# Width of the zero-padded moving operand in the tap and group-sum matmuls, with tidying of the pooled buffer

A Trainium2 kernel in raw Bass, reviewed for correctness before it was run.

## The reference

~~~python
import numpy as np
import jax
import jax.numpy as jnp
def _softmax(x, axis=-1):
    return jax.nn.softmax(x, axis=axis)
def _gelu(x):
    return jax.nn.gelu(x, approximate=True)
def _silu(x):
    return jax.nn.silu(x)
def _sigmoid(x):
    return jax.nn.sigmoid(x)
def _layernorm(x, axis=-1, eps=1e-5):
    m = jnp.mean(x, axis=axis, keepdims=True)
    v = jnp.var(x, axis=axis, keepdims=True)
    return (x - m) / jnp.sqrt(v + eps)
def _scatter_add(tgt, idx, src, axis=0):
    return tgt.at[idx].add(src)
def _segment_sum(src, seg, n):
    return jax.ops.segment_sum(src, seg, n)
kernel_name = 'mk_conv_preact_d2_conv_nchw1024_40ef30'
def setup_inputs(seed: int = 0):
    np.random.seed(seed)
    _w = jnp.asarray
    def _rec_inputs():
        import jax
        import jax.numpy as jnp
        _gk = jax.random.key(seed)
        x = -7.109e-05 + 0.9999 * jax.random.normal(jax.random.fold_in(_gk, 1), (16, 1024, 64, 64), jnp.float32)
        return x
    x = _rec_inputs()
    def _L0_conv_setup():
        import jax, jax.numpy as jnp
        import numpy as np
        CH = 1024
        HEADS = 8
        RED = 4
        PH, PW = (16, 16)
        DPH = max(CH // RED // HEADS, 1)
        TD = DPH * HEADS
        EPS_NORM = 1e-12
        EPS_BN = 1e-05
        def _l2norm(t):
            n = jnp.sqrt(jnp.sum(t * t, axis=-1, keepdims=True))
            return t / jnp.maximum(n, EPS_NORM)
        key = jax.random.key(seed)
        ks = jax.random.split(key, 6)
        b, h, w = (16, 64, 64)
        x = jax.random.normal(ks[0], (b, CH, h, w), dtype=jnp.float32)
        w_qkv = jax.random.normal(ks[1], (3 * TD, CH), dtype=jnp.float32) * (1.0 / np.sqrt(CH))
        temperature = jnp.ones((HEADS, 1, 1), dtype=jnp.float32)
        w_proj = jax.random.normal(ks[2], (CH, TD), dtype=jnp.float32) * (1.0 / np.sqrt(TD))
        bn_gamma = jnp.ones((CH,), dtype=jnp.float32)
        bn_beta = jnp.zeros((CH,), dtype=jnp.float32)
        return {'x': x, 'w_qkv': w_qkv, 'temperature': temperature, 'w_proj': w_proj, 'bn_gamma': bn_gamma, 'bn_beta': bn_beta}
    _L0_conv_all = _L0_conv_setup()
    _L0_conv_in = {k: v for k, v in _L0_conv_all.items() if k in ('w_qkv', 'temperature', 'w_proj', 'bn_gamma', 'bn_beta', )}
    del _L0_conv_all
    def _L1_conv_setup():
        import jax, jax.numpy as jnp
        import numpy as np
        from jax import lax
        GROUPS = 32
        EPS = 1e-05
        def _bilinear_resize(img, oh, ow):
            H, W = (img.shape[-2], img.shape[-1])
            def idx(n_in, n_out):
                x = (jnp.arange(n_out, dtype=jnp.float32) + 0.5) * (n_in / n_out) - 0.5
                x = jnp.clip(x, 0.0, n_in - 1)
                i0 = jnp.floor(x).astype(jnp.int32)
                i1 = jnp.minimum(i0 + 1, n_in - 1)
                return (i0, i1, x - i0)
            r0, r1, tr = idx(H, oh)
            c0, c1, tc = idx(W, ow)
            top = img[..., r0, :]
            bot = img[..., r1, :]
            row = top + (bot - top) * tr[:, None]
            left = row[..., c0]
            right = row[..., c1]
            return left + (right - left) * tc
        key = jax.random.key(seed)
        ks = jax.random.split(key, 12)
        b, c, h, w = (8, 1024, 64, 64)
        cg = c // GROUPS
        s = 1.0 / np.sqrt(cg)
        inp = {'x': jax.random.normal(ks[0], (b, c, h, w), jnp.float32), 'w1': jax.random.normal(ks[1], (cg, cg), jnp.float32) * s, 'b1': jax.random.normal(ks[2], (cg,), jnp.float32) * 0.01, 'gn_gamma': jnp.ones((cg,), jnp.float32), 'gn_beta': jnp.zeros((cg,), jnp.float32), 'w_dw': jax.random.normal(ks[3], (cg, 1, 3, 3), jnp.float32) * (1.0 / 3.0), 'b_dw': jax.random.normal(ks[4], (cg,), jnp.float32) * 0.01, 'w_pw': jax.random.normal(ks[5], (cg, cg), jnp.float32) * s, 'b_pw': jax.random.normal(ks[6], (cg,), jnp.float32) * 0.01, 'w_fp': jax.random.normal(ks[7], (cg, cg), jnp.float32) * s, 'b_fp': jax.random.normal(ks[8], (cg,), jnp.float32) * 0.01}
        return inp
    _L1_conv_all = _L1_conv_setup()
    _L1_conv_in = {k: v for k, v in _L1_conv_all.items() if k in ('w1', 'b1', 'gn_gamma', 'gn_beta', 'w_dw', 'b_dw', 'w_pw', 'b_pw', 'w_fp', 'b_fp', )}
    del _L1_conv_all
    return {
        "x": x,
        "L0_conv_w_qkv": _L0_conv_in["w_qkv"],
        "L0_conv_temperature": _L0_conv_in["temperature"],
        "L0_conv_w_proj": _L0_conv_in["w_proj"],
        "L0_conv_bn_gamma": _L0_conv_in["bn_gamma"],
        "L0_conv_bn_beta": _L0_conv_in["bn_beta"],
        "L1_conv_w1": _L1_conv_in["w1"],
        "L1_conv_b1": _L1_conv_in["b1"],
        "L1_conv_gn_gamma": _L1_conv_in["gn_gamma"],
        "L1_conv_gn_beta": _L1_conv_in["gn_beta"],
        "L1_conv_w_dw": _L1_conv_in["w_dw"],
        "L1_conv_b_dw": _L1_conv_in["b_dw"],
        "L1_conv_w_pw": _L1_conv_in["w_pw"],
        "L1_conv_b_pw": _L1_conv_in["b_pw"],
        "L1_conv_w_fp": _L1_conv_in["w_fp"],
        "L1_conv_b_fp": _L1_conv_in["b_fp"],
    }
def reference(x, L0_conv_w_qkv, L0_conv_temperature, L0_conv_w_proj, L0_conv_bn_gamma, L0_conv_bn_beta, L1_conv_w1, L1_conv_b1, L1_conv_gn_gamma, L1_conv_gn_beta, L1_conv_w_dw, L1_conv_b_dw, L1_conv_w_pw, L1_conv_b_pw, L1_conv_w_fp, L1_conv_b_fp):
    import jax
    import jax.numpy as jnp
    def _L0_conv_ref(x, w_qkv, temperature, w_proj, bn_gamma, bn_beta):
        import jax, jax.numpy as jnp
        import numpy as np
        CH = 1024
        HEADS = 8
        RED = 4
        PH, PW = (16, 16)
        DPH = max(CH // RED // HEADS, 1)
        TD = DPH * HEADS
        EPS_NORM = 1e-12
        EPS_BN = 1e-05
        def _l2norm(t):
            n = jnp.sqrt(jnp.sum(t * t, axis=-1, keepdims=True))
            return t / jnp.maximum(n, EPS_NORM)
        b, c, h, w = x.shape
        fh, fw = (h // PH, w // PW)
        xr = x.reshape(b, c, PH, fh, PW, fw).mean(axis=(3, 5))
        qkv = jnp.einsum('ochw->ohwc', jnp.zeros((1, 1, 1, 1)))
        qkv = jnp.einsum('bchw,oc->bohw', xr, w_qkv)
        q, k, v = jnp.split(qkv, 3, axis=1)
        L = PH * PW
        def to_heads(t):
            return t.reshape(b, HEADS, DPH, L).transpose(0, 1, 3, 2)
        q, k, v = (to_heads(q), to_heads(k), to_heads(v))
        q = _l2norm(q)
        k = _l2norm(k)
        attn = jnp.einsum('bhld,bhmd->bhlm', q, k) * temperature
        attn = jax.nn.softmax(attn, axis=-1)
        out = jnp.einsum('bhlm,bhmd->bhld', attn, v)
        out = out.transpose(0, 1, 3, 2).reshape(b, TD, PH, PW)
        out = jax.image.resize(out, (b, TD, h, w), method='bilinear')
        out = jnp.einsum('bchw,oc->bohw', out, w_proj)
        mean = out.mean(axis=(0, 2, 3), keepdims=True)
        var = out.var(axis=(0, 2, 3), keepdims=True)
        out = (out - mean) * jax.lax.rsqrt(var + EPS_BN)
        out = out * bn_gamma[None, :, None, None] + bn_beta[None, :, None, None]
        return out
    def _L1_conv_ref(x, w1, b1, gn_gamma, gn_beta, w_dw, b_dw, w_pw, b_pw, w_fp, b_fp):
        import jax, jax.numpy as jnp
        import numpy as np
        from jax import lax
        GROUPS = 32
        EPS = 1e-05
        def _bilinear_resize(img, oh, ow):
            H, W = (img.shape[-2], img.shape[-1])
            def idx(n_in, n_out):
                x = (jnp.arange(n_out, dtype=jnp.float32) + 0.5) * (n_in / n_out) - 0.5
                x = jnp.clip(x, 0.0, n_in - 1)
                i0 = jnp.floor(x).astype(jnp.int32)
                i1 = jnp.minimum(i0 + 1, n_in - 1)
                return (i0, i1, x - i0)
            r0, r1, tr = idx(H, oh)
            c0, c1, tc = idx(W, ow)
            top = img[..., r0, :]
            bot = img[..., r1, :]
            row = top + (bot - top) * tr[:, None]
            left = row[..., c0]
            right = row[..., c1]
            return left + (right - left) * tc
        b, c, h, w = x.shape
        cg = c // GROUPS
        bg = b * GROUPS
        gx = x.reshape(bg, cg, h, w)
        x_h = gx.mean(axis=3, keepdims=True)
        x_w = gx.mean(axis=2, keepdims=True)
        cat = jnp.concatenate([x_h, jnp.transpose(x_w, (0, 1, 3, 2))], axis=2)
        hw = jnp.einsum('oc,bcln->boln', w1, cat) + b1[None, :, None, None]
        xh_g, xw_g = (hw[:, :, :h], hw[:, :, h:])
        gated = gx * jax.nn.sigmoid(xh_g) * jax.nn.sigmoid(jnp.transpose(xw_g, (0, 1, 3, 2)))
        mu = gated.mean(axis=(-2, -1), keepdims=True)
        var = gated.var(axis=(-2, -1), keepdims=True)
        x1 = (gated - mu) / jnp.sqrt(var + EPS) * gn_gamma[None, :, None, None] + gn_beta[None, :, None, None]
        dw = lax.conv_general_dilated(gx, w_dw, window_strides=(1, 1), padding=((1, 1), (1, 1)), feature_group_count=cg, dimension_numbers=('NCHW', 'OIHW', 'NCHW'))
        dw = dw + b_dw[None, :, None, None]
        x2 = jnp.einsum('oc,bchw->bohw', w_pw, dw) + b_pw[None, :, None, None]
        freq_mag = jnp.abs(jnp.fft.rfft2(gx, norm='ortho'))
        fm = freq_mag.mean(axis=-1)
        fmap = _bilinear_resize(fm, h, w)
        freq_feat = fmap[:, None] * w_fp.sum(axis=1)[None, :, None, None] + b_fp[None, :, None, None]
        s1 = jax.nn.softmax(x1.mean(axis=(-2, -1)), axis=-1)
        s2 = jax.nn.softmax(x2.mean(axis=(-2, -1)), axis=-1)
        wts = jnp.einsum('bc,bchw->bhw', s1, x2) + jnp.einsum('bc,bchw->bhw', s2, x1)
        weights = wts[:, None] + freq_feat
        return (gx * jax.nn.sigmoid(weights)).reshape(b, c, h, w)
    def _gn(v, G=32, eps=1e-5):
        B_, C_, H_, W_ = v.shape
        g = v.reshape(B_, G, C_ // G, H_, W_)
        m = jnp.mean(g, axis=(2, 3, 4), keepdims=True)
        s = jnp.var(g, axis=(2, 3, 4), keepdims=True)
        return ((g - m) / jnp.sqrt(s + eps)).reshape(v.shape)
    def _ln_c(v, eps=1e-6):
        m = jnp.mean(v, axis=1, keepdims=True)
        s = jnp.var(v, axis=1, keepdims=True)
        return (v - m) / jnp.sqrt(s + eps)
    def _ln_t(v, eps=1e-5):
        m = jnp.mean(v, axis=-1, keepdims=True)
        s = jnp.var(v, axis=-1, keepdims=True)
        return (v - m) / jnp.sqrt(s + eps)
    def _to_tokens(v):
        B_, C_, H_, W_ = v.shape
        return v.reshape(B_, C_, H_ * W_).transpose(0, 2, 1)
    def _from_tokens(t, like):
        B_, C_, H_, W_ = like.shape
        return t.transpose(0, 2, 1).reshape(B_, C_, H_, W_)
    x = x + _L0_conv_ref(_gn(x), L0_conv_w_qkv, L0_conv_temperature, L0_conv_w_proj, L0_conv_bn_gamma, L0_conv_bn_beta)
    x = x + _L1_conv_ref(_gn(x), L1_conv_w1, L1_conv_b1, L1_conv_gn_gamma, L1_conv_gn_beta, L1_conv_w_dw, L1_conv_b_dw, L1_conv_w_pw, L1_conv_b_pw, L1_conv_w_fp, L1_conv_b_fp)
    return x
_drawn_inputs = setup_inputs
def setup_inputs(seed=0):
    import zlib
    import numpy as np
    out = dict(_drawn_inputs(seed))
    spreads = {'L0_conv_temperature': (1.0, 0.6),
     'L0_conv_bn_gamma': (1.0, 0.2),
     'L0_conv_bn_beta': (0.0, 0.1),
     'L1_conv_gn_gamma': (1.0, 0.6),
     'L1_conv_gn_beta': (0.0, 0.8)}
    factors = {'L1_conv_w1': 8.0,
     'L1_conv_b1': 64.0,
     'L1_conv_w_dw': 2.899,
     'L1_conv_b_dw': 56.426,
     'L1_conv_w_pw': 3.28,
     'L1_conv_b_pw': 64.0,
     'L1_conv_b_fp': 61.87}
    for name, (base, spread) in spreads.items():
        noise = np.random.default_rng([zlib.crc32(name.encode()), seed]).standard_normal(out[name].shape)
        drawn = base * np.exp(spread * noise) if base else spread * noise
        out[name] = jnp.asarray(drawn.astype(out[name].dtype))
    for name, factor in factors.items():
        out[name] = (out[name] * factor).astype(out[name].dtype)
    return out
~~~

## The kernel before

This version passed the check below.

Parts that the change does not touch are left out, as marked.

~~~python
import math
from contextlib import ExitStack
import numpy as np
import concourse.bass as bass
from concourse import mybir
F32 = mybir.dt.float32
BF16 = mybir.dt.bfloat16
ALU = mybir.AluOpType
ACT = mybir.ActivationFunctionType
AX = mybir.AxisListType
B, CH, H, W = 16, 1024, 64, 64
PIX = H * W
P = 128
TPB = CH // P
NT = B * TPB
GC = 32
NG = P // GC
HEADS, DPH = 8, 32
TD = HEADS * DPH
PH = PW = 16
LOW = PH * PW
EPS = 1e-5
KW = W // 2 + 1
HH = H // 2
PARTS = 3
ARG_ROWS = PARTS * NG * (1 + PARTS)
def constants():
# ... lines 28 to 30 left out
    cos, sin = np.cos(ang) / 8, np.sin(ang) / 8
    fh = np.concatenate([cos[:, :33], sin[:, 1:32]], axis=1)
    c["dft_h"] = np.kron(np.eye(2), fh)
    wc = np.zeros((2, 64, 2, 2, 32))
# ... lines 35 to 44 left out
    for i in range(64):
# ... lines 46 to 49 left out
        ures[i % 2, i1, i // 2] += x - i0
    c["resize"] = np.concatenate([np.einsum("gk,ci->gcik", np.eye(NG), ures[a] / KW).reshape(P, P)
                                   for a in range(2)], axis=1)
    shifts = []
    for dh in (-1, 0, 1):
        for dw in (-1, 0, 1):
            for d in (-1, 0, 1):
# ... lines 57 to 63 left out
                if m.any():
                    shifts.append(m.reshape(P, P))
    c["shifts"] = np.concatenate(shifts, axis=1)
    up = np.zeros((64, 16))
    for o in range(64):
# ... lines 69 to 72 left out
    wr = np.array([[7, 1], [5, 3], [3, 5], [1, 7]]) / 8.0
    u = np.einsum("dr,ws->rsdw", wr, up).reshape(2, 1, 16, 256)
    c["upsample"] = np.broadcast_to(u.transpose(1, 0, 2, 3), (3, 2, 16, 256)).reshape(96, 256)
    g = up.T @ up
    kk = np.kron(g, g)
    c["up_gram"] = np.concatenate([kk[:P], kk[P:]], axis=1)
    c["ident"] = np.eye(P)
    c["group_ones"] = np.kron(np.eye(NG), np.ones((GC, GC)))
    c["group_sel"] = np.kron(np.eye(NG), np.ones((GC, 1)))
    c["group_cols"] = np.tile(np.kron(np.eye(NG), np.ones((GC, 1))), (1, HH))
    c["chan_sel"] = np.tile(np.eye(GC), (NG, 1))
    return {"c_" + n: np.ascontiguousarray(a, dtype=np.float32) for n, a in c.items()}
ARG_BANKS = [0, 1, 2, 3, 5, 4, 0, 1]
SCORE_BANKS = [6, 3]
EARLY = 4
STREAM = 96
TAP_FILLS = [(0, 11), (11, 11), (22, 10)]
SHIFT_PLAN = [(kh * 3 + kw, d) for kh in range(3) for kw in range(3) for d in (-1, 0, 1)
              if any(0 <= ho + (kh - 1) - 2 * d < 2 for ho in range(2))]
class Steps:
    def __init__(self, sem, names):
        self.sem, self.names, self.pos = sem, names, 0
    def done(self, name):
        assert self.names[self.pos] == name, (self.names[self.pos], name)
        self.pos = (self.pos + 1) % len(self.names)
        return self.sem
    def at(self, i, name):
        return i * len(self.names) + self.names.index(name) + 1
def begun(i):
    return not isinstance(i, int) or i >= 0
def build(nc, a, out):
# ... lines 104 to 106 left out
    low3 = nc.dram_tensor("low3", [NT, 3, 18 * PW, P], BF16, kind="Internal").ap()
    turn = nc.dram_tensor("turn", [2, P, PIX], F32, kind="Internal").ap()
    map_turn = nc.dram_tensor("map_turn", [2, HH, NG, PARTS, P], BF16, kind="Internal").ap()
    with ctx:
        def sb(name, cols, dt=F32, parts=P):
            return ctx.enter_context(nc.sbuf_tensor(name, [parts, cols], dt))
        def sem(name):
            return ctx.enter_context(nc.semaphore(name))
        def steps(name, names):
            return Steps(sem(name), names)
        bank = [ctx.enter_context(nc.psum_tensor(f"bank{k}", [P, 512], F32)) for k in range(8)]
        ident = sb("ident", P)
        gones = sb("group_ones", P)
        gsel = sb("group_sel", NG)
        gcols = sb("group_cols", P)
        csel = sb("chan_sel", GC)
        dft_h = sb("dft_h", P)
        dft_w = sb("dft_w", 3 * P)
        spread = sb("spread", P)
        resize_half = sb("resize_half", 4 * P, F32, 64)
        resize = sb("resize", 2 * P)
        shifts = sb("shifts", len(SHIFT_PLAN) * P)
        upmat = sb("upmat", 256, BF16, 96)
        w1bd = sb("w1bd", P)
        wpbd = sb("wpbd", P)
        wptbd = sb("wptbd", P)
        colw = sb("colw", 16)
        B1, GAMMA, BETA, BDW, BPW, BFP = range(6)
        wdw = sb("wdw", 9)
        taps = sb("taps", STREAM)
        half = sb("half", 2)
        argw = sb("argw", P, BF16, ARG_ROWS)
        fpw = sb("fpw", 4, BF16)
        argw_t = sb("argw_t", ARG_ROWS)
        wts0 = sb("wts0", 1)
        beta_row = sb("beta_row", GC)
        cw = sb("cw", 64)
        consts = [(ident, "c_ident"), (gones, "c_group_ones"), (gsel, "c_group_sel"), (csel, "c_chan_sel"), (gcols, "c_group_cols"),
                  (dft_h, "c_dft_h"), (dft_w, "c_dft_w"),
                  (spread, "c_spread"), (resize, "c_resize"), (shifts, "c_shifts")]
        ARENA = 46000
        arena = sb("arena", ARENA)
        at = [0]
        def carve(cols, dt=F32, parts=P):
            n = cols if dt == F32 else cols // 2
            v = arena[0:parts, at[0]:at[0] + n]
            at[0] += n
            assert at[0] <= ARENA, at[0]
            return v if dt == F32 else v.bitcast(BF16)
        XR = 4
        oall = carve(2 * B * LOW).rearrange("p (o b l) -> p o b l", o=2, b=B)
        gram = carve(2 * LOW).rearrange("p (k l) -> p k l", k=2)
        wp = carve(2 * CH).rearrange("p (o c) -> p o c", o=2)
        cov = carve(2 * TD).rearrange("p (o d) -> p o d", o=2)
        mark = at[0]
        xr = [carve(PIX) for _ in range(XR)]
        wq = carve(TPB * 3 * TD).rearrange("p (t o) -> p t o", t=TPB)
        pooled = [carve(TPB * LOW).rearrange("p (t l) -> p t l", t=TPB) for _ in range(1)] * 2
        xn = carve(TPB * LOW).rearrange("p (t l) -> p t l", t=TPB)
        st = carve(2 * TPB)
        gn = carve(8 * TPB)
        tempc = carve(2)
        qk = carve(4 * LOW).rearrange("p (o l) -> p o l", o=4)
        qk2 = carve(4 * LOW).rearrange("p (o l) -> p o l", o=4)
        vt = carve(2 * TD).rearrange("p (m d) -> p m d", m=2)
        prob = carve(2 * LOW).rearrange("p (l m) -> p l m", l=2)
        probT = carve(2 * LOW).rearrange("p (m l) -> p m l", m=2)
        hc = carve(8)
        oT = carve(2 * TD).rearrange("p (l d) -> p l d", l=2)
        ko = carve(2 * TD).rearrange("p (l d) -> p l d", l=2)
        junk1 = carve(PIX, BF16)
        at[0] = mark
        omean = carve(2)
        zw = carve(2 * CH).rearrange("p (o c) -> p o c", o=2)
        wm = carve(2 * CH).rearrange("p (o c) -> p o c", o=2)
        bmean, bvar, bgam, bbet = carve(CH), carve(CH), carve(CH), carve(CH)
        ob = carve(2 * LOW).rearrange("p (o l) -> p o l", o=2)
        ylow = [carve(CH) for _ in range(2)]
        part = [[carve(CH, BF16) for _ in range(3)] for _ in range(2)]
        ones = carve(P)
        at[0] = 0
        XS = carve(PIX)
        X = [carve(PIX) for _ in range(2)]
        YS = [carve(17 * P, BF16, 96).rearrange("p (i c) -> p i c", i=17) for _ in range(2)]
        GT = carve(PIX)
        G2 = carve(PIX)
        AH = carve(PIX)
        MAG = carve(2048)
        SQ = [carve(512) for _ in range(2)]
        SIG = [carve(1024) for _ in range(4)]
        TR = carve(2048)
        JUNK = carve(PIX, BF16)
        TP = carve(9 * NG * 34).rearrange("p (t h g) -> p t h g", t=9, g=NG)
        TG = carve(NG * HH)
        ROWS = carve(PIX, BF16, ARG_ROWS)
        RC = carve(P)
        CATS = [carve(P) for _ in range(2)]
        FRL = carve(GC)
        EDGE = carve(6)
        POWER = carve(1)
        SHW = [carve(P) for _ in range(2)]
        PAR = [carve(32) for _ in range(2)]
        SM = carve(64)
        FR = carve(32)
        ALG = carve(STREAM)
        EO = carve(P)
        ALT = [carve(64) for _ in range(2)]
        ALTT = carve(P, F32, 64)
        SQN = carve(64)
        NYM = carve(64)
        FM = carve(P, F32, 64)
        MAP = carve(2 * PARTS * P, BF16).rearrange("p (m s x) -> p m s x", m=2, s=PARTS)
        REST = [carve(P) for _ in range(2)]
        cst = sem("consts_landed")
        upl = sem("upmat_landed")
        zeroed = sem("tables_zeroed")
        blocks = sem("blocks_landed")
        xl = [sem(f"x_slot{k}_landed") for k in range(XR)]
        vector_setup = steps("vector_setup", ["wfp", "sel", "hi", "hif", "r1", "mid", "midf", "lo", "selw0", "selw1", "selw2", "max", "rsum", "s1", "p", "wp9", "taps", "c0", "c1", "wts0", "argw", "half0", "half1"])
        scalar_setup = steps("scalar_setup", ["exprow", "expcol"])
        tensor_setup = steps("tensor_setup", ["argw", "p", "const"])
        vector_pool = steps("vector_pool", ["pool", "sum"])
        scalar_squares = steps("scalar_squares", ["sq"])
        tensor_imagestats = steps("tensor_imagestats", ["stats"])
        vector_imagestats = steps("vector_imagestats", ["mean", "msq", "var0", "var", "rstd", "r16", "shift"]
                      + [f"xn{t}" for t in range(TPB)])
        scalar_imagestats = steps("scalar_imagestats", ["std"])
        tensor_qkv = steps("tensor_qkv", ["qk", "v", "norms"])
# ... lines 235 to 255 left out
        YL = [sem(f"low_slot{k}_landed") for k in range(2)]
# ... lines 257 to 285 left out
        N_CONST = len(consts) + 7 + 8
        @block.sync
        def _(sp):
# ... lines 289 to 302 left out
            sp.wait_ge(zeroed, 1)
            for g in range(NG):
                s = slice(g * GC, g * GC + GC)
                sp.dma_start(w1bd[s, s], a["w1_t"]).then_inc(blocks, 16)
                sp.dma_start(wpbd[s, s], a["w_pw"]).then_inc(blocks, 16)
                sp.dma_start(wptbd[s, s], a["w_pw_t"]).then_inc(blocks, 16)
            def load1(b, s):
                n = b * TPB + s - XR
                if begun(n):
                    sp.wait_ge(scalar_squares.sem, scalar_squares.at(n, "sq"))
                    sp.wait_ge(vector_pool.sem, vector_pool.at(n, "pool"))
                sp.dma_start(xr[s % XR], x_tiles[b * TPB + s]).then_inc(xl[s % XR], 16)
            for s in range(TPB):
# ... lines 316 to 368 left out
            def map_in(i, m):
                sp.wait_ge(map_stored, 16 * (2 * i + 1 + m))
                if m == 0 and begun(i - 1):
                    sp.wait_ge(tensor_back.sem, tensor_back.at(i - 1, "arg7"))
                n = PARTS * NG
                for j in range((1, PARTS)[m]):
                    r = n * (m + j)
# ... lines 376 to 448 left out
        def _(act):
# ... lines 450 to 453 left out
            def square1(b, s):
# ... lines 455 to 458 left out
                if begun(b * TPB + s - 1):
                    act.wait_ge(scalar_squares.sem, scalar_squares.at(b * TPB + s - 1, "sq"))
                act.activation(junk1, xr[s % XR], ACT.Square, accum_out=st[:, TPB + s:TPB + s + 1]).then_inc(scalar_squares.done("sq"), 1)
            def image1(b):
                act.wait_ge(vector_imagestats.sem, vector_imagestats.at(b, "var"))
                act.activation(gn[:, 24:32], gn[:, 16:24], ACT.Sqrt).then_inc(scalar_imagestats.done("std"), 1)
            def lengths1(b):
                act.wait_ge(vector_qkv.sem, vector_qkv.at(b, "copy"))
# ... lines 467 to 471 left out
            def head1(n, h):
                act.wait_ge(vector_head.sem, vector_head.at(n, "max"))
                for l in range(2):
                    act.activation(prob[:, l, :], bank[SCORE_BANKS[h % 2]][:, l * LOW:(l + 1) * LOW], ACT.Exp, bias=hc[:, l:l + 1],
                                   accum_out=hc[:, 2 + l:3 + l]).then_inc(scalar_head.done(f"exp{l}"), 1)
            def next_tiles(b):
# ... lines 478 to 512 left out
            def gate_stats(i):
                act.wait_ge(vector_gate.sem, vector_gate.at(i, "gated"))
                act.wait_ge(scalar_front.sem, scalar_front.at(i, "sq"))
                act.activation(JUNK, GT, ACT.Square, accum_out=SM[:, 1:2]).then_inc(scalar_gate.done("sq"), 1)
            def gate_softmax(i):
                act.wait_ge(vector_gate.sem, vector_gate.at(i, "max"))
# ... lines 519 to 521 left out
            def taps2(i):
                for k, (c0, n) in enumerate(TAP_FILLS):
                    act.wait_ge(tensor_taps.sem, tensor_taps.at(i, f"t{k}"))
                    if k == 0:
                        if begun(i - 1):
                            act.wait_ge(tensor_back.sem, tensor_back.at(i - 1, "wmap"))
                    act.activation(TP[:, :, 1 + c0:1 + c0 + n, :],
                                   bank[4 + k % 2][:, 0:36 * n].rearrange("p (c t g) -> p t c g", t=9, g=NG),
                                   ACT.Copy).then_inc(scalar_taps.done(f"t{k}"), 1)
                    if k == 1:
# ... lines 532 to 618 left out
        def _(dve):
            dve.wait_ge(cst, 16 * N_CONST)
            dve.memset(taps[:, :], 0.0).then_inc(vector_taps_zero.done("zero"), 1)
            dve.memset(cov, 0.0).then_inc(vector_cov_zero.done("zero"), 1)
            dve.tensor_reduce(cw[:, 32:33], cw[:, 0:32], axis=AX.X, op=ALU.add).then_inc(vector_setup.done("wfp"), 1)
            dve.wait_ge(vector_setup.sem, vector_setup.at(0, "wfp"))
            by_group = gsel[:, :].unsqueeze(2).to_broadcast([P, NG, PARTS])
            aw = argw_t[:, :].rearrange("p (j g s) -> p j g s", j=1 + PARTS, s=PARTS)
            dve.tensor_copy(aw[:, 0], by_group).then_inc(vector_setup.done("sel"), 1)
# ... lines 628 to 637 left out
            for j in range(PARTS):
                dve.tensor_scalar(aw[:, 1 + j], by_group, cw[:, 44 + j:45 + j], None,
                                  ALU.mult).then_inc(vector_setup.done(f"selw{j}"), 1)
            dve.tensor_reduce(cw[:, 33:34], beta_row[:, :], axis=AX.X, op=ALU.max,
                              negate=True).then_inc(vector_setup.done("max"), 1)
            dve.wait_ge(scalar_setup.sem, scalar_setup.at(0, "expcol"))
# ... lines 644 to 651 left out
            dve.wait_ge(vector_taps_zero.sem, vector_taps_zero.at(0, "zero"))
            dve.tensor_tensor(taps[:, 0:36].rearrange("p (t g) -> p t g", g=NG),
                              cw[:, 52:61].unsqueeze(2).to_broadcast([P, 9, NG]),
                              gsel[:, :].unsqueeze(1).to_broadcast([P, 9, NG]), op=ALU.mult).then_inc(vector_setup.done("taps"), 1)
            dve.tensor_tensor(cw[:, 36:37], cw[:, 35:36], colw[:, BPW:BPW + 1], op=ALU.mult).then_inc(vector_setup.done("c0"), 1)
            dve.wait_ge(vector_setup.sem, vector_setup.at(0, "c0"))
            dve.scalar_tensor_tensor(cw[:, 43:44], colw[:, BDW:BDW + 1], cw[:, 42:43], cw[:, 36:37],
                                     op0=ALU.mult, op1=ALU.add).then_inc(vector_setup.done("c1"), 1)
            dve.wait_ge(tensor_setup.sem, tensor_setup.at(0, "const"))
            dve.tensor_copy(wts0[:, :], bank[0][:, 1:2]).then_inc(vector_setup.done("wts0"), 1)
            dve.tensor_copy(argw[:, :], bank[0][0:ARG_ROWS, 128:256]).then_inc(vector_setup.done("argw"), 1)
            dve.tensor_scalar(half[:, 0:1], colw[:, B1:B1 + 1], 0.5, None, ALU.mult).then_inc(vector_setup.done("half0"), 1)
            dve.tensor_scalar(half[:, 1:2], colw[:, BFP:BFP + 1], 0.5, None, ALU.mult).then_inc(vector_setup.done("half1"), 1)
            def pool1(b, s):
                dve.wait_ge(xl[s % XR], 16 * (2 * b + s // XR + 1))
                if s == 0 and begun(b - 1):
                    dve.wait_ge(vector_imagestats.sem, vector_imagestats.at(b - 1, f"xn{TPB - 1}"))
                dve.tensor_reduce(pooled[0][:, s, :].rearrange("p (r c) -> p r c", r=PH),
                                  xr[s % XR].rearrange("p (r a c e) -> p r c a e", r=PH, a=4, c=PW),
                                  axis=AX.XY, op=ALU.add).then_inc(vector_pool.done("pool"), 1)
                dve.wait_ge(vector_pool.sem, vector_pool.at(b * TPB + s, "pool"))
                if s == 0:
                    if begun(b - 1):
                        dve.wait_ge(tensor_imagestats.sem, tensor_imagestats.at(b - 1, "stats"))
                dve.tensor_reduce(st[:, s:s + 1], pooled[0][:, s, :], axis=AX.X, op=ALU.add).then_inc(vector_pool.done("sum"), 1)
            def image1(b):
                dve.wait_ge(tensor_imagestats.sem, tensor_imagestats.at(b, "stats"))
                n = 1.0 / (GC * PIX)
                dve.tensor_scalar(gn[:, 0:8], bank[0][:, 0:8], n, None, ALU.mult).then_inc(vector_imagestats.done("mean"), 1)
                dve.wait_ge(vector_imagestats.sem, vector_imagestats.at(b, "mean"))
                dve.tensor_tensor(gn[:, 8:16], gn[:, 0:8], gn[:, 0:8], op=ALU.mult).then_inc(vector_imagestats.done("msq"), 1)
                dve.wait_ge(vector_imagestats.sem, vector_imagestats.at(b, "msq"))
                dve.scalar_tensor_tensor(gn[:, 16:24], bank[0][:, 8:16], n, gn[:, 8:16], op0=ALU.mult,
                                         op1=ALU.subtract).then_inc(vector_imagestats.done("var0"), 1)
                dve.wait_ge(vector_imagestats.sem, vector_imagestats.at(b, "var0"))
                dve.tensor_scalar(gn[:, 16:24], gn[:, 16:24], EPS, None, ALU.add).then_inc(vector_imagestats.done("var"), 1)
                dve.wait_ge(scalar_imagestats.sem, scalar_imagestats.at(b, "std"))
                dve.reciprocal(gn[:, 32:40], gn[:, 24:32]).then_inc(vector_imagestats.done("rstd"), 1)
                dve.wait_ge(vector_imagestats.sem, vector_imagestats.at(b, "rstd"))
                dve.tensor_scalar(gn[:, 40:48], gn[:, 32:40], 1.0 / 16, None, ALU.mult).then_inc(vector_imagestats.done("r16"), 1)
                dve.scalar_tensor_tensor(gn[:, 48:56], gn[:, 0:8], -1.0, gn[:, 32:40], op0=ALU.mult,
                                         op1=ALU.mult).then_inc(vector_imagestats.done("shift"), 1)
                dve.wait_ge(vector_imagestats.sem, vector_imagestats.at(b, "shift"))
                if begun(b - 1):
                    dve.wait_ge(tensor_qkv.sem, tensor_qkv.at(b - 1, "v"))
                for t in range(TPB):
                    dve.tensor_scalar(xn[:, t, :], pooled[0][:, t, :], gn[:, 40 + t:41 + t], gn[:, 48 + t:49 + t],
                                      ALU.mult, ALU.add).then_inc(vector_imagestats.done(f"xn{t}"), 1)
            def lengths1(b):
                dve.wait_ge(tensor_qkv.sem, tensor_qkv.at(b, "qk"))
                dve.tensor_copy(qk[:, 0:2, :], bank[1][:, :].rearrange("p (o l) -> p o l", o=2))
                dve.tensor_copy(qk[:, 2:4, :], bank[2][:, :].rearrange("p (o l) -> p o l", o=2)).then_inc(vector_qkv.done("copy"), 1)
                dve.wait_ge(tensor_qkv.sem, tensor_qkv.at(b, "v"))
                dve.tensor_copy(vt, bank[3][:, :].rearrange("p (m d) -> p m d", m=2)).then_inc(vector_qkv.done("v"), 1)
                dve.wait_ge(scalar_qkv.sem, scalar_qkv.at(b, "norm"))
                dve.tensor_scalar(qk2, qk2, 1e-12, None, ALU.max).then_inc(vector_qkv.done("floor"), 1)
                dve.wait_ge(vector_qkv.sem, vector_qkv.at(b, "floor"))
                dve.reciprocal(qk2, qk2).then_inc(vector_qkv.done("recip"), 1)
                dve.wait_ge(vector_qkv.sem, vector_qkv.at(b, "recip"))
                for o in range(2):
                    ins = dve.scalar_tensor_tensor(qk[:, o, :], qk[:, o, :], tempc[:, o:o + 1], qk2[:, o, :],
                                                   op0=ALU.mult, op1=ALU.mult)
                ins.then_inc(vector_qkv.done("qn"), 1)
                dve.tensor_tensor(qk[:, 2:4, :], qk[:, 2:4, :], qk2[:, 2:4, :], op=ALU.mult).then_inc(vector_qkv.done("kn"), 1)
            def head_max(n, h):
                dve.wait_ge(tensor_scores.sem, tensor_scores.at(n, "scores"))
                dve.tensor_reduce(hc[:, 0:2], bank[SCORE_BANKS[h % 2]][:, :].rearrange("p (l m) -> p l m", l=2), axis=AX.X,
                                  op=ALU.max, negate=True).then_inc(vector_head.done("max"), 1)
            def head_scale(n):
# ... lines 721 to 773 left out
            for o in range(2):
                dve.tensor_reduce(omean[:, o:o + 1], oall[:, o, :, :].rearrange("p b l -> p (b l)"), axis=AX.X,
                                  op=ALU.add).then_inc(vector_bn.done(f"osum{o}"), 1)
            dve.wait_ge(vector_bn.sem, vector_bn.at(0, "osum1"))
            dve.tensor_scalar(omean, omean, 1.0 / (B * LOW), None, ALU.mult).then_inc(vector_bn.done("omean"), 1)
            dve.wait_ge(tensor_bn.sem, tensor_bn.at(0, "z"))
            for k in range(4):
# ... lines 781 to 841 left out
            dve.memset(EDGE, 0.0).then_inc(vector_pads.done("edge"), 1)
            dve.memset(ALG, 0.0).then_inc(vector_pads.done("alpha"), 1)
            def add_low(i, u):
                dve.wait_ge(x_landed, 16 * (i + 1))
# ... lines 846 to 851 left out
            def sums(i, u):
                dve.wait_ge(vector_front.sem, vector_front.at(i, "add7"))
                dve.tensor_reduce(EO.rearrange("p (h e) -> p h e", e=2), X[u].rearrange("p (h w e) -> p h e w", h=64, e=2),
                                  axis=AX.X, op=ALU.add).then_inc(vector_front.done("pairs"), 1)
                dve.wait_ge(vector_front.sem, vector_front.at(i, "pairs"))
                dve.tensor_tensor(RC[:, 0:64], EO[:, 0:P:2], EO[:, 1:P:2], op=ALU.add).then_inc(vector_front.done("rows"), 1)
# ... lines 858 to 861 left out
                if begun(i - 2):
                    dve.wait_ge(scalar_back.sem, scalar_back.at(i - 2, "mean3"))
                dve.tensor_reduce(PAR[u][:, 0:1], RC[:, 0:64], axis=AX.X, op=ALU.add).then_inc(vector_front.done("total"), 1)
            def variance(i, u):
                par = PAR[u]
# ... lines 867 to 886 left out
            def gate_input(i, u):
# ... lines 888 to 891 left out
                dve.tensor_scalar(CATS[u], RC, par[:, 8:9], par[:, 7:8], ALU.mult, ALU.add).then_inc(vector_front.done("cat"), 1)
            ggrid = GT.rearrange("p (h w) -> p h w", h=64)
            def filter_mean(i, u):
                cat = CATS[u]
                grid = X[u].rearrange("p (h w) -> p h w", h=64)
                dve.wait_ge(vector_front.sem, vector_front.at(i, "cat"))
                if begun(i - 1):
                    dve.wait_ge(scalar_gate.sem, scalar_gate.at(i - 1, "expcol"))
                dve.tensor_reduce(SM[:, 20:21], cat[:, 0:64], axis=AX.X, op=ALU.add).then_inc(vector_gate.done("tot"), 1)
                dve.tensor_copy(EDGE[:, 2::-2], cat[:, 0:64:63]).then_inc(vector_gate.done("edges0"), 1)
                dve.tensor_copy(EDGE[:, 5:2:-2], cat[:, 64:128:63]).then_inc(vector_gate.done("edges1"), 1)
# ... lines 903 to 914 left out
                dve.wait_ge(vector_gate.sem, vector_gate.at(i, "fw"))
                dve.tensor_reduce(SM[:, 7:8], FR[:, 16:25], axis=AX.X, op=ALU.add).then_inc(vector_gate.done("dw"), 1)
                dve.wait_ge(vector_gate.sem, vector_gate.at(i, "dw"))
                dve.tensor_scalar(SM[:, 8:9], SM[:, 7:8], 1.0 / 64, colw[:, BDW:BDW + 1], ALU.mult,
# ... lines 919 to 937 left out
            def gate_small(i):
# ... lines 939 to 942 left out
                dve.wait_ge(tensor_gate.sem, tensor_gate.at(i, "lrow"))
                dve.tensor_reduce(SM[:, 10:11], bank[7][:, 320:352], axis=AX.X, op=ALU.max,
                                  negate=True).then_inc(vector_gate.done("max"), 1)
            def weights(i):
# ... lines 947 to 958 left out
                dve.wait_ge(vector_gate.sem, vector_gate.at(i, "alpha"))
                dve.tensor_scalar(ALG[:, 0:NG], gsel[:, :], SM[:, 16:17], None, ALU.mult).then_inc(vector_gate.done("alg"), 1)
                dve.tensor_tensor(SM[:, 17:18], SM[:, 16:17], SM[:, 2:3], op=ALU.mult).then_inc(vector_gate.done("am"), 1)
                dve.wait_ge(vector_gate.sem, vector_gate.at(i, "am"))
# ... lines 963 to 1062 left out
        def _(pe):
            mm = pe.matmul
            pe.wait_ge(cst, 16 * N_CONST)
            pe.wait_ge(upl, 16 * 1)
            pe.wait_ge(blocks, 16 * (3 * NG))
            pe.wait_ge(vector_setup.sem, vector_setup.at(0, "selw2"))
            mm(bank[0][0:ARG_ROWS, 128:256], argw_t[:, :], ident[:, :], start=True, stop=True).then_inc(tensor_setup.done("argw"), 1)
# ... lines 1070 to 1074 left out
            def image1(b):
                pe.wait_ge(vector_pool.sem, vector_pool.at(b * TPB + TPB - 1, "sum"))
                pe.wait_ge(scalar_squares.sem, scalar_squares.at(b * TPB + TPB - 1, "sq"))
                if begun(b - 1):
                    pe.wait_ge(vector_imagestats.sem, vector_imagestats.at(b - 1, "var0"))
                mm(bank[0][:, 0:16], gones[:, :], st, start=True, stop=True).then_inc(tensor_imagestats.done("stats"), 1)
                pe.wait_ge(vector_imagestats.sem, vector_imagestats.at(b, "xn7"))
                if begun(b - 1):
                    pe.wait_ge(vector_image_end.sem, vector_image_end.at(b - 1, "oT"))
                for o in range(4):
                    for t in range(TPB):
                        ins = mm(bank[1 + o // 2][:, (o % 2) * LOW:(o % 2 + 1) * LOW], wq[:, t, o * P:(o + 1) * P],
                                 xn[:, t, :], start=(t == 0), stop=(t == TPB - 1))
                ins.then_inc(tensor_qkv.done("qk"), 1)
                for m in range(2):
                    for t in range(TPB):
                        ins = mm(bank[3][:, m * TD:(m + 1) * TD], xn[:, t, m * P:(m + 1) * P],
                                 wq[:, t, 2 * TD:3 * TD], start=(t == 0), stop=(t == TPB - 1))
                ins.then_inc(tensor_qkv.done("v"), 1)
# ... lines 1094 to 1098 left out
            def head_scores(b, h):
# ... lines 1100 to 1104 left out
                for l in range(2):
                    ins = mm(bank[SCORE_BANKS[h % 2]][:, l * LOW:(l + 1) * LOW], qk[lo:lo + 32, o, l * P:(l + 1) * P],
                             qk[lo:lo + 32, 2 + o, :], start=True, stop=True)
                ins.then_inc(tensor_scores.done("scores"), 1)
            def head_transpose(b, h):
# ... lines 1110 to 1113 left out
                for m in range(2):
                    for l in range(2):
                        ins = pe.transpose(bank[7][:, m * LOW + l * P:m * LOW + (l + 1) * P],
                                           prob[:, l, m * P:(m + 1) * P], ident[:, :])
                ins.then_inc(tensor_head.done("transpose"), 1)
            def head_out(b, h):
# ... lines 1120 to 1123 left out
                for m in range(2):
                    mm(bank[1][lo:lo + 32, o * LOW:(o + 1) * LOW], vt[:, m, d], probT[:, m, :],
                       start=(m == 0), stop=(m == 1))
                for l in range(2):
# ... lines 1128 to 1206 left out
                if begun(i - 1):
                    pe.wait_ge(vector_gate.sem, vector_gate.at(i - 1, "kcon"))
                mm(bank[7][:, 0:2], gones[:, :], PAR[u][:, 0:2], start=True, stop=True).then_inc(tensor_front.done("stats"), 1)
            def gate(i, u):
                pe.wait_ge(vector_front.sem, vector_front.at(i, "cat"))
                mm(bank[7][:, 128:256], w1bd[:, :], CATS[u], start=True, stop=True).then_inc(tensor_gate.done("w1"), 1)
            def taps2(i, u):
                pe.wait_ge(vector_front.sem, vector_front.at(i, "gx"))
                for k, (c0, n) in enumerate(TAP_FILLS):
                    if k == 2:
                        pe.wait_ge(scalar_taps.sem, scalar_taps.at(i, "t0"))
                    else:
                        if begun(i - 1):
                            pe.wait_ge(vector_back.sem, vector_back.at(i - 1, ("gsum", "wmap")[k]))
                    for c in range(n):
                        ins = mm(bank[4 + k % 2][:, 36 * c:36 * c + STREAM], X[u][:, (c0 + c) * P:(c0 + c + 1) * P],
                                 taps[:, :], start=True, stop=True)
                    ins.then_inc(tensor_taps.done(f"t{k}"), 1)
            def pointwise(i):
                pe.wait_ge(vector_gate.sem, vector_gate.at(i, "dwb"))
                pe.wait_ge(scalar_gate.sem, scalar_gate.at(i, "sig"))
                mm(bank[7][:, 64:65], wptbd[:, :], SM[:, 8:9], start=True, stop=True).then_inc(tensor_gate.done("pw"), 1)
            def logits(i):
                pe.wait_ge(vector_gate.sem, vector_gate.at(i, "lsel"))
                mm(bank[7][:, 320:352], gones[:, :], FRL, start=True, stop=True).then_inc(tensor_gate.done("lrow"), 1)
            def constant(i):
                pe.wait_ge(vector_gate.sem, vector_gate.at(i, "kc"))
                mm(bank[7][:, 66:67], gcols[:, :], SM[:, 18:19], start=True, stop=True).then_inc(tensor_gate.done("const"), 1)
            def row_transform(i, k):
                if k == 0:
                    pe.wait_ge(g2l, 16 * (2 * (i + 1)))
# ... lines 1238 to 1253 left out
            def column_transform(i, k):
# ... lines 1255 to 1258 left out
                else:
                    pe.wait_ge(scalar_spectrum.sem, scalar_spectrum.at(i, f"w{k - 2}"))
                c0 = 2 * (half_ * 16 + octet * 8)
                dst = bank[2 + k % 2][:, :].rearrange("p (c k) -> p c k", k=32)
                mm(dst, dft_w[:, 0:P], ah[:, c0:c0 + 16, sign:sign + 32], start=True, stop=False)
                mm(dst[:, :, 1 - sign:32 - sign], dft_w[:, (1 + sign) * P:(2 + sign) * P], ah[:, c0:c0 + 16, 33:64],
                   start=False, stop=True).then_inc(tensor_spectrum.done(f"w{k}"), 1)
            def channel_sum(i):
                pe.wait_ge(scalar_spectrum.sem, scalar_spectrum.at(i, "root1"))
                pe.wait_ge(scalar_spectrum.sem, scalar_spectrum.at(i, "nyqsq"))
                mag = MAG.rearrange("p (s c k) -> p s c k", s=2, k=64)
                dst = bank[6][0:64, 128:256].rearrange("p (s k) -> p s k", s=2)
                for c in range(16):
                    ins = mm(dst, spread[:, 64 - 2 * c:P - 2 * c], mag[:, :, c, :], start=(c == 0), stop=(c == 15))
                ins.then_inc(tensor_spectrum.done("chan"), 1)
            def group_sum(i, part):
                pe.wait_ge(vector_gate.sem, vector_gate.at(i, "alg"))
                if begun(i - 1):
                    pe.wait_ge(scalar_back.sem, scalar_back.at(i - 1, "sig5"))
                else:
                    pe.wait_ge(scalar_taps.sem, scalar_taps.at(i, "t2"))
                for c in range(16 * part, 16 * part + 16):
                    ins = mm(bank[4][:, NG * c:NG * c + STREAM], GT[:, c * P:(c + 1) * P], ALG, start=True, stop=True)
                ins.then_inc(tensor_back.done(f"gsum{part}"), 1)
            def weight_map(i):
                pe.wait_ge(vector_back.sem, vector_back.at(i, "gsum"))
                for n, (tap, d) in enumerate(SHIFT_PLAN):
                    mm(bank[5][:, 0:128], TP[:, tap, 1 + d:33 + d, :], shifts[:, n * P:(n + 1) * P],
                       start=(n == 0), stop=False)
                mm(bank[5][:, 0:128], TG, ident[:, :], start=False, stop=True).then_inc(tensor_back.done("wmap"), 1)
            def frequency_map(i):
                pe.wait_ge(scalar_spectrum.sem, scalar_spectrum.at(i, "fm1"))
                for k in range(2):
                    dst = bank[6][:, 64 * k:64 + 64 * k]
                    mm(dst, resize[:, k * P:(k + 1) * P], NYM, start=True, stop=False)
                    for j in range(2):
                        ins = mm(dst, resize_half[:, (2 * j + k) * P:(2 * j + k + 1) * P], FM[:, 64 * j:64 * j + 64],
                                 start=False, stop=(j == 1))
# ... lines 1297 to 1360 left out
def laid_out(inputs):
    g = {k: np.ascontiguousarray(v) for k, v in inputs.items()}
    def col(v):
        return np.tile(v.reshape(GC, -1), (NG, 1))
    return {
        "x": g["x"],
        "w_qkv_t": g["L0_conv_w_qkv"].T,
        "w_proj_t": g["L0_conv_w_proj"].T,
        "temperature": np.repeat(g["L0_conv_temperature"].reshape(2, 4), DPH, axis=1).T,
        "bn_gamma": g["L0_conv_bn_gamma"], "bn_beta": g["L0_conv_bn_beta"],
        "w1_t": g["L1_conv_w1"].T, "w_pw": g["L1_conv_w_pw"], "w_pw_t": g["L1_conv_w_pw"].T,
# ... lines 1372 to 1374 left out
        "beta_row": np.tile(g["L1_conv_gn_beta"].reshape(1, GC), (P, 1)),
    }
def kernel(**inputs):
# ... lines 1378 to 1381 left out
    for name, v in {**laid_out(inputs), **constants()}.items():
        v = np.ascontiguousarray(v)
        arrays[f"in_{name}"] = v
        args[name] = nc.dram_tensor(f"in_{name}", v.shape, mybir.dt.from_np(v.dtype), kind="ExternalInput").ap()
    out = nc.dram_tensor("out", (B, CH, H, W), F32, kind="ExternalOutput").ap()
# ... lines 1387 to 1390 left out
~~~

## The change

The tap products and the attention-weighted group sums stream a small moving operand padded with zero columns, so that each matmul has a reasonable length. The change drops the separate `STREAM = 96` constant and pads both operands, `taps` and `ALG`, to the full width `P = 128`, with the PSUM output slices widened to match. It also replaces the one-element list `pooled`, which was repeated twice, with the single buffer it always was.

~~~diff
--- before.py
+++ after.py
@@ -84,9 +84,8 @@
     return {"c_" + n: np.ascontiguousarray(a, dtype=np.float32) for n, a in c.items()}
 ARG_BANKS = [0, 1, 2, 3, 5, 4, 0, 1]
 SCORE_BANKS = [6, 3]
 EARLY = 4
-STREAM = 96
 TAP_FILLS = [(0, 11), (11, 11), (22, 10)]
 SHIFT_PLAN = [(kh * 3 + kw, d) for kh in range(3) for kw in range(3) for d in (-1, 0, 1)
               if any(0 <= ho + (kh - 1) - 2 * d < 2 for ho in range(2))]
 class Steps:
@@ -132,9 +131,9 @@
         wptbd = sb("wptbd", P)
         colw = sb("colw", 16)
         B1, GAMMA, BETA, BDW, BPW, BFP = range(6)
         wdw = sb("wdw", 9)
-        taps = sb("taps", STREAM)
+        taps = sb("taps", P)
         half = sb("half", 2)
         argw = sb("argw", P, BF16, ARG_ROWS)
         fpw = sb("fpw", 4, BF16)
         argw_t = sb("argw_t", ARG_ROWS)
@@ -160,9 +159,9 @@
         cov = carve(2 * TD).rearrange("p (o d) -> p o d", o=2)
         mark = at[0]
         xr = [carve(PIX) for _ in range(XR)]
         wq = carve(TPB * 3 * TD).rearrange("p (t o) -> p t o", t=TPB)
-        pooled = [carve(TPB * LOW).rearrange("p (t l) -> p t l", t=TPB) for _ in range(1)] * 2
+        pooled = carve(TPB * LOW).rearrange("p (t l) -> p t l", t=TPB)
         xn = carve(TPB * LOW).rearrange("p (t l) -> p t l", t=TPB)
         st = carve(2 * TPB)
         gn = carve(8 * TPB)
         tempc = carve(2)
@@ -207,9 +206,9 @@
         SHW = [carve(P) for _ in range(2)]
         PAR = [carve(32) for _ in range(2)]
         SM = carve(64)
         FR = carve(32)
-        ALG = carve(STREAM)
+        ALG = carve(P)
         EO = carve(P)
         ALT = [carve(64) for _ in range(2)]
         ALTT = carve(P, F32, 64)
         SQN = carve(64)
@@ -665,16 +664,16 @@
             def pool1(b, s):
                 dve.wait_ge(xl[s % XR], 16 * (2 * b + s // XR + 1))
                 if s == 0 and begun(b - 1):
                     dve.wait_ge(vector_imagestats.sem, vector_imagestats.at(b - 1, f"xn{TPB - 1}"))
-                dve.tensor_reduce(pooled[0][:, s, :].rearrange("p (r c) -> p r c", r=PH),
+                dve.tensor_reduce(pooled[:, s, :].rearrange("p (r c) -> p r c", r=PH),
                                   xr[s % XR].rearrange("p (r a c e) -> p r c a e", r=PH, a=4, c=PW),
                                   axis=AX.XY, op=ALU.add).then_inc(vector_pool.done("pool"), 1)
                 dve.wait_ge(vector_pool.sem, vector_pool.at(b * TPB + s, "pool"))
                 if s == 0:
                     if begun(b - 1):
                         dve.wait_ge(tensor_imagestats.sem, tensor_imagestats.at(b - 1, "stats"))
-                dve.tensor_reduce(st[:, s:s + 1], pooled[0][:, s, :], axis=AX.X, op=ALU.add).then_inc(vector_pool.done("sum"), 1)
+                dve.tensor_reduce(st[:, s:s + 1], pooled[:, s, :], axis=AX.X, op=ALU.add).then_inc(vector_pool.done("sum"), 1)
             def image1(b):
                 dve.wait_ge(tensor_imagestats.sem, tensor_imagestats.at(b, "stats"))
                 n = 1.0 / (GC * PIX)
                 dve.tensor_scalar(gn[:, 0:8], bank[0][:, 0:8], n, None, ALU.mult).then_inc(vector_imagestats.done("mean"), 1)
@@ -694,9 +693,9 @@
                 dve.wait_ge(vector_imagestats.sem, vector_imagestats.at(b, "shift"))
                 if begun(b - 1):
                     dve.wait_ge(tensor_qkv.sem, tensor_qkv.at(b - 1, "v"))
                 for t in range(TPB):
-                    dve.tensor_scalar(xn[:, t, :], pooled[0][:, t, :], gn[:, 40 + t:41 + t], gn[:, 48 + t:49 + t],
+                    dve.tensor_scalar(xn[:, t, :], pooled[:, t, :], gn[:, 40 + t:41 + t], gn[:, 48 + t:49 + t],
                                       ALU.mult, ALU.add).then_inc(vector_imagestats.done(f"xn{t}"), 1)
             def lengths1(b):
                 dve.wait_ge(tensor_qkv.sem, tensor_qkv.at(b, "qk"))
                 dve.tensor_copy(qk[:, 0:2, :], bank[1][:, :].rearrange("p (o l) -> p o l", o=2))
@@ -1218,9 +1217,9 @@
                     else:
                         if begun(i - 1):
                             pe.wait_ge(vector_back.sem, vector_back.at(i - 1, ("gsum", "wmap")[k]))
                     for c in range(n):
-                        ins = mm(bank[4 + k % 2][:, 36 * c:36 * c + STREAM], X[u][:, (c0 + c) * P:(c0 + c + 1) * P],
+                        ins = mm(bank[4 + k % 2][:, 36 * c:36 * c + P], X[u][:, (c0 + c) * P:(c0 + c + 1) * P],
                                  taps[:, :], start=True, stop=True)
                     ins.then_inc(tensor_taps.done(f"t{k}"), 1)
             def pointwise(i):
                 pe.wait_ge(vector_gate.sem, vector_gate.at(i, "dwb"))
@@ -1277,9 +1276,9 @@
                     pe.wait_ge(scalar_back.sem, scalar_back.at(i - 1, "sig5"))
                 else:
                     pe.wait_ge(scalar_taps.sem, scalar_taps.at(i, "t2"))
                 for c in range(16 * part, 16 * part + 16):
-                    ins = mm(bank[4][:, NG * c:NG * c + STREAM], GT[:, c * P:(c + 1) * P], ALG, start=True, stop=True)
+                    ins = mm(bank[4][:, NG * c:NG * c + P], GT[:, c * P:(c + 1) * P], ALG, start=True, stop=True)
                 ins.then_inc(tensor_back.done(f"gsum{part}"), 1)
             def weight_map(i):
                 pe.wait_ge(vector_back.sem, vector_back.at(i, "gsum"))
                 for n, (tap, d) in enumerate(SHIFT_PLAN):
~~~

## The check

The check is the build for the chip, then a run in the instruction-level simulator with its race detector on. The run must end, and the outputs must be finite and agree with the reference within bounds. The ways it can end:

A. it passes
B. a data race: two accesses to the same memory (SBUF, PSUM or DRAM) that nothing orders, a PSUM bank conflict among them
C. a semaphore race: a wait that different increments can meet, or an increment or clear that is not ordered with a wait and can change what the wait sees
D. deadlock or hang: instructions wait on each other for ever, whether the build finds the cycle, the simulator stops, or the run times out
E. NaN or inf turns up in an output or on the way
F. wrong values: finite, but they differ from the reference by more than the check allows
G. a read of memory that was never written or still holds another tile's data, or an access out of bounds
H. the build refuses the kernel: no space, an operand or instruction that the hardware rules do not allow, or a check of the builder such as low-precision accumulation
I. the chip stops the program with an error

## The review, before the run

**PSUM extents (most exposed).** The outputs of `taps2` are now `bank[4 + k % 2][:, 36 * c:36 * c + P]`.
- Fills 0 and 1 have n = 11, so the last slice is 360:488. Fill 2 has n = 10 and ends at 452. All fit in 512 columns.
- In `group_sum`, c reaches 31, so the last slice is 124:252.
- No matmul crosses a bank.

**Overlapping outputs.** Neighbouring matmuls overlap on purpose.
- Each has `start=True`, and c ascends, so chunk c+1 overwrites the zero tail of chunk c. After the last chunk the useful columns 0:36n are intact and only the tail holds zeros.
- ScalarE reads `[:, 0:36 * n]`, which excludes that tail.
- In `group_sum`, part 0 writes up to column 188. Part 1 starts at 64 and rewrites 64:128 with real data. The old width already spilled to 156, so the same part order was needed before.

**Written bits.** The Trainium skill's PSUM page says a `first_mm` matmul clears the bits of the whole bank in the quadrants it writes. The clearing therefore does not depend on the width. The accumulating `wmap` group lies in bank 5. `taps2(i)` at k = 1 waits for `vector_back` "wmap" of i-1 before touching that bank.

**Ordering on banks 4 and 5.**
- Fill 0 waits for "gsum" of i-1, and fill 1 for "wmap" of i-1.
- Fill 2 waits for `scalar_taps` "t0" of the same i.
- `group_sum` waits for "sig5" of i-1, or for "t2" on the first trip.
- No wait or increment changed, so all semaphore counts stay as they were.
- New bytes are bank 4 columns 220:252 (group sum), 420:452 (fill 2) and 456:488 (fill 0), and bank 5 columns 456:488. Lost data would need a separate small tenant there.
- Visible small results sit in banks 0, 6 and 7, and the 128-column `wmap` result in columns 0:128 of bank 5. `ARG_BANKS` also names 4 and 5; eight such banks for 4096 pixels imply full-bank use, which would already have overlapped the old slices.

**Uninitialised reads.** `dve.memset(taps[:, :], 0.0)` and `dve.memset(ALG, 0.0)` cover the whole widened tensors. Later writes touch only `taps[:, 0:36]` and `ALG[:, 0:NG]`, so columns up to 127 stay zero. PE already waits for `vector_setup` and for "alg".

**Space.**
- The last-phase arena sums to 43631 words before and 43663 after, against 46000.
- Phase 1 is unchanged, ending at 44634.
- The standalone tensors come to about 4626 words, so the total is about 202.5 KB per partition. The skill's SBUF page gives about 208 KiB usable. The extra 128 bytes for `taps` fit.

**Aliasing between phases.** Everything carved after `ALG` moves by 32 words.
- `ALG` is 42255:42383 and `EO` is 42383:42511, both still inside phase 1's `ko` (42074:42586).
- `ALT` at 42511:42639 still straddles `ko` and `junk1`. The rest stays inside `junk1` (42586:44634).
- Each buffer overlaps the same old tenants as before, so the phase-boundary waits need to cover nothing new.
- Bf16 views still start on whole fp32 words.

**`pooled`.** `[carve(...) for _ in range(1)] * 2` was one buffer listed twice, and every shown use took `pooled[0]`. The three shown uses become `pooled[:, s, :]` or `pooled[:, t, :]`, with the same shape and address. The waits on "xn7" of b-1 before reuse and on "pool" before the sum are untouched.

**Numerics.** The added columns multiply finite data by zero and never enter a result that is read. The useful columns have the same operands and the same contraction.

**Names.** `STREAM` is gone from all shown uses: two tensors and two matmul slices. A forgotten use in an omitted line would raise an error at build.

**Least trusted place.** The widened PSUM tails in banks 4 and 5 deserve the least trust, because omitted code could keep a small result at columns 456:488 or 220:252. Nothing shown does.

Chances: A 93%, B 2.5%, C 0.5%, D 0.5%, E 0.5%, F 1%, G 0.5%, H 1%, I 0.5%.

Forecast: A.

## The result

The version passed the check.

## Which parts matter

Each of these was run through the same check:

- the change without its part at lines 88 to 88 (from `STREAM = 96`) of the kernel before: passed the check
- the change without its part at lines 669 to 676 (from `dve.tensor_reduce(pooled[0][:, s, :].rearrange("p (r c) -> p r c", r=P`) of the kernel before: was refused by the build ("IndexError: too many indices for AP: access pattern is 2-dimensional, but 3 were indexed /   line 1386, in kernel: build(nc, args, out) /   line 617, in build: @block.vector")

## Why

The version passed, and nothing in the printed change alters the useful columns that the tap and group-sum matmuls produce.

**PSUM extents.** The output slices in `taps2` are now `bank[4 + k % 2][:, 36 * c:36 * c + P]`. With `TAP_FILLS = [(0, 11), (11, 11), (22, 10)]` the last slice of an 11-chunk fill is 360:488, and that of the 10-chunk fill is 324:452. Both lie inside 512 columns. The room left is now small: a twelfth chunk would end at 396 + 128 = 524, past the bank, where the old width ended at 492. An edit of the fills to 12 chunks together with this width would have broken it (not run). In `group_sum` the last slice is 124:252.

**Overlapping zero tails.** Each matmul writes its useful columns and then a run of zeros that falls on its right-hand neighbours.
- The result survives because PE issues c in ascending order with `start=True`, so each chunk overwrites the tail left on it.
- The reader takes `[:, 0:36 * n]`, and the final tail lies beyond that range.
- In `group_sum`, part 0 now spills over 64:188. Part 1 rewrites its own 64:128 afterwards.
- The calls that place part 1 after part 0 are left out above. The old width spilled over 64:156, so it needed the same order, and that version passed.
- Descending c would put zeros over finished data (not run).

**Zeros in the operands.** `dve.memset(taps[:, :], 0.0)` covers the widened tensor whole, and so does `dve.memset(ALG, 0.0)`. Later printed writes touch only `taps[:, 0:36]` and `ALG[:, 0:NG]`. For `taps`, a memset with the old width written as a number would have left columns 96:128 unwritten, and the matmul would have read memory that was never written there (not run). `ALG` is carved from the arena over the first phase's `ko`, so there the same slip would have read whatever that phase left (not run).

**Other users of banks 4 and 5.** No wait or increment was edited. Fill 0 still waits for "gsum" of the trip before, fill 1 for "wmap", and fill 2 for "t0" of its own trip. Taken writer by writer, the newly reached columns are 220:252 (group sum), 420:452 (fill 2) and 456:488 (fills 0 and 1); in bank 4 the old fill 0 already covered the first two ranges. The pass means that the race detector reported no unordered access there in this run, including by lines left out above.

**Space and aliasing.** `ALG` grows by 32 words, so the last phase ends at word 43663 of `ARENA = 46000`. Each shifted buffer stays over the same first-phase buffers as before. The separate tensor `taps` adds 128 bytes per partition.

**`pooled`.** The old list held one buffer twice, so `pooled[0]` was that buffer. Once `pooled` is the access pattern itself, `pooled[0]` drops a dimension. The run without the edit of the uses in `pool1` shows this directly. The build refused it with "IndexError: too many indices for AP: access pattern is 2-dimensional, but 3 were indexed". That part must therefore accompany the edit of the declaration.

**`STREAM`.** Keeping `STREAM = 96` also passed. Deleting it is tidying and has no effect.

**What is not settled.** No run separates the widened operands from the widened output slices. No run measures time, so nothing shows whether 128 columns are faster or slower than 96.

## On a chip

The Trainium skill's PSUM page says two engines on one bank and quadrant at once raise an error even at different columns; the waits on banks 4 and 5 are unchanged, but each matmul now occupies its bank for longer, and although the check counts a PSUM bank conflict as a data race, nothing shown tells whether the simulator judges one by bank and quadrant or by address. Whether the wider stream helps or costs time on a chip was not measured.

## The review in hindsight

The forecast was right. The deciding step was to count the widened slices ("the last slice is 360:488", "the last slice is 124:252") and to check that the zero tails are either rewritten by the next chunk or lie outside `[:, 0:36 * n]`. Noting that both memsets cover the whole tensor closed the unwritten-read suspicion, and summing the arena closed space and aliasing.

One gap is real. Under **Names** the review considered a forgotten `STREAM`, but under **`pooled`** it did not say what a forgotten `pooled[0]` would do. The run without that part gives the answer: an `IndexError` at build. The declaration, `carve(TPB * LOW).rearrange("p (t l) -> p t l", t=TPB)`, is three-dimensional, so `pooled[0][:, s, :]` asks for three indices of a two-dimensional pattern. The review's outcome did not depend on this, since all three printed uses are edited.

## What to carry to other kernels

When a padded operand is widened, recompute the last output slice of every fill against the bank, and check that each reader stops before the final tail. Check also that the memset behind the padding covers the new width and that overlapping outputs are written in an order that leaves real data last. When a list of buffers becomes one buffer, edit every use together with the declaration: here a leftover `[0]` dropped a dimension and the build refused it.
